# A change to a kernel

A Trainium2 kernel in raw Bass. Each change is traced through the code before it is run; then its result is given, and at the end why.

## The inputs

From the reference program:

~~~python
kernel_name = 'mk_metaformer_d4_conv_nhwc256_r4_f9f41d'
~~~

The reference program's inputs, by name, type and shape:

~~~text
x: float32 [2, 16, 16, 64]
L0_conv_in_proj_w: float32 [64, 256]
L0_conv_conv_w: float32 [128, 128, 3, 3]
L0_conv_conv_b: float32 [128]
L0_conv_xproj_w: float32 [192, 128]
L0_conv_dt_w: float32 [4, 128, 16]
L0_conv_dt_b: float32 [4, 128]
L0_conv_A_logs: float32 [4, 128, 16]
L0_conv_Ds: float32 [4, 128]
L0_conv_out_proj_w: float32 [128, 64]
L0_ffn_Wr: float32 [64, 8]
L0_ffn_br: float32 [8]
L0_ffn_ln_g: float32 [8, 64]
L0_ffn_ln_b: float32 [8, 64]
L0_ffn_W1: float32 [8, 64, 256]
L0_ffn_b1: float32 [8, 256]
L0_ffn_W2: float32 [8, 256, 64]
L0_ffn_b2: float32 [8, 64]
L1_conv_qkv_w: float32 [192, 64]
L1_conv_qkv_b: float32 [192]
L1_conv_proj_w: float32 [64, 64]
L1_conv_proj_b: float32 [64]
L1_conv_rpb: float32 [8, 13, 13]
L1_ffn_Wg: float32 [64, 8]
L1_ffn_bg: float32 [8]
L1_ffn_W1: float32 [8, 64, 256]
L1_ffn_b1: float32 [8, 256]
L1_ffn_W2: float32 [8, 256, 64]
L1_ffn_b2: float32 [8, 64]
L2_conv_W1: float32 [64, 16]
L2_conv_b1: float32 [16]
L2_conv_W2: float32 [16, 36]
L2_conv_b2: float32 [36]
L2_ffn_gate_w: float32 [64, 8]
L2_ffn_gate_b: float32 [8]
L2_ffn_w1: float32 [8, 64, 256]
L2_ffn_b1: float32 [8, 256]
L2_ffn_w2: float32 [8, 256, 64]
L2_ffn_b2: float32 [8, 64]
L3_conv_W: float32 [64, 64]
L3_ffn_gate_w: float32 [64, 16]
L3_ffn_gate_b: float32 [16]
L3_ffn_w1: float32 [16, 64, 128]
L3_ffn_w2: float32 [16, 64, 128]
L3_ffn_w3: float32 [16, 128, 64]
~~~

## The kernel

This version passes the check below. Parts that the changes do not touch are left out, as marked.

~~~python
from contextlib import ExitStack
import concourse.bass as bass
from concourse import mybir
import numpy as np
ALU = mybir.AluOpType
ACT = mybir.ActivationFunctionType
F32 = mybir.dt.float32
BF16 = mybir.dt.bfloat16
X_AXIS = mybir.AxisListType.X
P = 128
BATCH, SIDE, CH = 2, 16, 64
TOKENS = BATCH * SIDE * SIDE
TB = TOKENS // P
HALVES = P // CH
BANK = 512
BIG = 1.0e30
FLT_MAX = 3.4028234663852886e38
INNER, STATE, RANK, DIRS = 128, 16, 16, 4
TILE_CH = P // STATE
GROUPS = 4
PER_GROUP = 32 // TILE_CH
SEQ = SIDE * SIDE
PARTS = 3
PAIRS_PER_DIR = GROUPS * PER_GROUP // 2
PAIRS = DIRS * PAIRS_PER_DIR
HC_SLOTS = 4
PAD = SIDE + 2
HEADS, HEAD_CH, WIN = 8, 8, 7
KEY_ROWS = 11
KEYS = KEY_ROWS * SIDE
KEY_HALF = KEYS // 2
KEY_ROW0 = [0, 5]
UNITS = TB * HEADS
TAPS, INV_GROUPS, INV_HID = 9, 4, 16
TAP_BLOCKS = [(0, 1), (4, 5), (6, 7), (3, 2), (8,)]
CAPACITY = 80
E_OF = [8, 8, 8, 16]
HID_BLOCKS = [16, 16, 16, 16]
LN_OF_FFN = [1, 3, 5, 7]
EPS = [1e-6, 1e-5, 1e-6, 1e-5, 1e-6, 1e-5, 1e-6, 1e-5]
RING = 8
W1_CHUNKS = [(1, 0), (2, 0), (3, 0), (3, 2048)]
WARM_NORM = 16
LOG_FROM = 2.0 ** -6
LOG_C2, LOG_C1, LOG_C0 = 0.32755528, -1.5263569653, 3.0529197377
def build(nc, d, out):
    ctx = ExitStack()
    with ctx:
        def sb(name, shape, dt=F32):
            return ctx.enter_context(nc.sbuf_tensor(name, shape, dt))
        def sem(name):
            return ctx.enter_context(nc.semaphore(name))
        ps = ctx.enter_context(nc.psum_tensor("ps", [P, 8, BANK], F32))
        def bank(i):
            return ps[:, i, :]
        c32 = sb("c32", [P, C32_COLS])
        c16 = sb("c16", [P, C16_COLS], BF16)
        def k32(name):
            o, n = C32_AT[name]
            return c32[:, o:o + n]
        def k16(name):
            o, n = C16_AT[name]
            return c16[:, o:o + n]
        ident, anti, stack_i = k32("ident"), k32("anti"), k32("stack_i")
        to_scan, anti_to_scan = k32("to_scan"), k32("anti_to_scan")
        state_sum = k32("state_sum").rearrange("p (m c) -> p m c", c=32)
        tap_sum = k32("tap_sum").rearrange("p (r c) -> p r c", c=CH)
        window = k32("window").rearrange("p (q k) -> p q k", k=KEYS)
        ident16, tri16, ones16 = k16("ident"), k16("tri"), k16("ones")
        spread = k16("spread").rearrange("p (m c) -> p m c", c=P)
        spread_w = {8: k16("spread_w8").rearrange("p (m c) -> p m c", c=P),
# ... lines 72 to 76 left out
        def col(name, i=0):
            o = COLS_AT[name][0] + i
            return cols[:, o:o + 1]
        def colv(name):
            o, n = COLS_AT[name]
            return cols[:, o:o + n]
        def row(name):
            o, n = ROWS_AT[name]
            return rows[:, o:o + n]
        x = sb("x", [P, 9, TB, CH])
        xn = sb("xn", [P, TB, HALVES * CH])
        xt = sb("xt", [P, TOKENS])
        stats = sb("stats", [P, TB, 6])
        mv = sb("mv", [P, TB, 2])
# ... lines 91 to 110 left out
        def view(at, n):
            return arena[:, at:at + n]
# ... lines 113 to 132 left out
        zmax = view(14848, 2048).rearrange("p (k l) -> p k l", k=DIRS)
        zmin = [view(16896, 512)] + [xn.rearrange("p t c -> p (t c)"), xt[:], sb("zmin_3", [P, 512])[:]]
        gated = view(2560, 512)
        hid = view(0, RING * 512).rearrange("p (r l) -> p r l", r=RING)
# ... lines 137 to 145 left out
        x_rest = view(31368, 512)
        x_last = view(31880, 512)
        w2 = [sb("w2_0", [P, 16, CH])[:]] + [view(19456 + 1024 * f, 1024).rearrange("p (b c) -> p b c", c=CH) for f in range(3)]
        qf, kf = view(0, 512), view(512, 512)
# ... lines 150 to 164 left out
        wp = sb("wp", [P, TB, 48], BF16)
        wt = view(10752, 256).bitcast(BF16)[0:48]
        nan_a = view(11008, 256)
        nan_b, finite = view(23688, 256), view(23944, 256).bitcast(mybir.dt.uint32)
        mx = sb("mx", [P, UNITS]); nmx = sb("nmx", [P, UNITS]); rsum = sb("rsum", [P, UNITS]); rrec = sb("rrec", [P, UNITS])
        load = {n: sem("l_" + n) for n in LOADS}
        dve_step, pool_step = sem("dve_step"), sem("pool_step")
        var_ready, rstd_ready, ln_ready = sem("var_ready"), sem("rstd_ready"), sem("ln_ready")
        xt_padded, w_i2_padded = sem("xt_padded"), sem("w_i2_padded")
        xt_ps, xt_sb, resid = sem("xt_ps"), sem("xt_sb"), sem("resid")
        zeroed = sem("zeroed")
        zmax_ready, log_at_ready = sem("zmax_ready"), sem("log_at_ready")
        prep_ps, fdt_ps, aexp_ready, aneg_ready = sem("prep_ps"), sem("fdt_ps"), sem("aexp_ready"), sem("aneg_ready")
        fdt_sb, bias_seen, w1_scaled = sem("fdt_sb"), sem("bias_seen"), sem("w1_scaled")
        xi_ps, z_ps, xp_ready, conv_ps, u0_ready = sem("xi_ps"), sem("z_ps"), sem("xp_ready"), sem("conv_ps"), sem("u0_ready")
        zs_ready = sem("zs_ready")
        rev_ps, u_ready, dts_ps, delta_ready = sem("rev_ps"), sem("u_ready"), sem("dts_ps"), sem("delta_ready")
        delta_u_ready, rest_ready, rest_pool = [sem("delta_u_dve"), sem("delta_u_pool")], sem("rest_ready"), sem("rest_pool")
        abs_ready, z_ready, log_ready, z1_ready = sem("abs_ready"), sem("z_ready"), sem("log_ready"), sem("z1_ready")
        w_staged, w_rest, w_split = sem("w_staged"), sem("w_rest"), sem("w_split")
        x_rest_ready, x_last_ready, x_twice = sem("x_rest_ready"), sem("x_last_ready"), sem("x_twice")
        zmin_ready, u_back_ready = sem("zmin_ready"), sem("u_back_ready")
        b1f_ready, hc_last = sem("b1f_ready"), sem("hc_last")
# ... lines 188 to 204 left out
        def high(v2d):
            return v2d.bitcast(BF16).rearrange("p (l two) -> p l two", two=2)[:, :, 1]
        def tiles(v, n=TB):
            return v.rearrange("p (t e) -> p t e", t=n)
        def spread_last(v, n):
            return v.unsqueeze(2).to_broadcast([v.shape[0], v.shape[1], n])
        def probs_copy(eng, h, g):
            eng.wait_ge(pt_ps, 2 * h + g + 1)
            if h >= 2:
                eng.wait_ge(pv, h - 1)
            src, dst = bank(5 + g)[0:KEY_HALF], pt[:, 2 * (h % 2) + g]
            if g == 0:
                eng.activation(dst, src, ACT.Copy).then_inc(pt_sb[0], 1)
            else:
                eng.tensor_copy(dst, src).then_inc(pt_sb[1], 1)
        pt_sb = [sem("pt_sb_act"), sem("pt_sb_dve")]
        qz_ready = [sem("qz_ready_dve"), sem("qz_ready_act")]
        def columns_first(v):
            return v.rearrange("p (b h w) -> p b w h", b=2, h=SIDE)
        def grid(v):
            return v.rearrange("p (b h w) -> p b h w", b=2, h=SIDE)
        def delta_u(eng, k):
            on = int(k > 0)
            if k:
                eng.wait_ge(u_ready, 1)
                eng.wait_ge(u_back_ready, 2)
            eng.wait_ge(delta_ready, k + 1)
            eng.tensor_tensor(dd[:, k, 1], dd[:, k, 0], u[:, k], ALU.mult).then_inc(delta_u_ready[on], 1)
        def lost(eng, k):
            eng.wait_ge(z1_ready, k + 1)
            eng.tensor_tensor(z1[k], zmax[:, k], z1[k], ALU.subtract).then_inc(lost_ready, 1)
        def log1p(eng, k):
            on = int(k > 0)
            eng.wait_ge(lost_ready, k + 1)
            eng.wait_ge(log_ready, k + 1)
            eng.tensor_tensor(z1[k], z1[k], dd[:, k, 1], ALU.add).then_inc(log1p_ready[on], 1)
        pair_tiles = [[(2 * (i % 2) + s, (i % PAIRS_PER_DIR) // 2) for s in range(2)] for i in range(PAIRS)]
        @block.sync
        def _(sp):
            def get(name, dst, src):
                sp.dma_start(dst, src).then_inc(load[name], 16)
            get("x", x[:, 0], d["x"].rearrange("(t p) c -> p t c", p=P))
            get("c32", c32[:], d["c32"])
            get("cols", cols[:], d["cols"])
            get("w_in", w_in, d["w_in"])
            get("alog", alog, d["alog"])
            get("w_xdt", w_xdt, d["w_xdt"])
            get("w_dt", w_dt, d["w_dt"])
            get("w_conv", w_conv, d["w_conv"])
            get("w_bc", w_bc[:], d["w_bc"])
            get("c16", c16[:], d["c16"])
            get("rows", rows[:], d["rows"].partition_broadcast(P))
            get("w1_0", w1[CH:P, :], d["w1_0"])
            def stack(k):
                if k == 1:
                    sp.wait_ge(lost_ready, DIRS)
                    sp.wait_ge(log_ready, DIRS)
                if k >= 2:
                    sp.wait_ge(dspread, 2 * PAIRS_PER_DIR * (k - 1))
                    sp.wait_ge(uspread, PAIRS_PER_DIR * (k - 1))
                for part in range(PARTS):
                    if part == 0:
                        sp.wait_ge(delta_u_ready[k > 0], max(k, 1))
                    else:
                        sp.wait_ge(rest_ready, 2 * k + part)
                    if part == 2 and k:
                        sp.wait_ge(rest_pool, k)
                    src = dd[:, k] if part == 0 else res[:, k % 2, part - 1]
                    sp.dma_start(stk[32 * part:32 * part + 32, k % 2], src).then_inc(stacked[k % 2], 16)
            get("w_out", w_out[:], d["w_out"])
            for f in range(4):
                get(f"wr_{f}", wr[f][:], d[f"wr_{f}"])
            stack(0)
            get("w2_0", w2[0], d["w2_0"])
            get("rpb", bias[:], d["rpb"])
            stack(1)
            get("w_qk", w_qk[:], d["w_qk"])
            get("w_v", w_v[:], d["w_v"])
            get("w_pr", w_pr[:], d["w_pr"])
            stack(2)
            get("w_i1", w_i1[:], d["w_i1"])
            sp.wait_ge(w_i2_padded, 1)
            get("w_i2", w_i2[0:INV_HID + 1], d["w_i2"])
            get("w_pt", w_pt[:], d["w_pt"])
            stack(3)
            sp.wait_ge(sum_done, PAIRS // 2)
            for c, (f, first) in enumerate(W1_CHUNKS):
                if c:
                    sp.wait_ge(w_split, 2 * c)
                for half in range(2):
                    sp.dma_start(stage[CH * half:CH * half + CH], d[f"w1_{f}"][:, first:first + 2048]).then_inc(w_staged, 16)
                if f > c:
                    get(f"w2_{f}", w2[f], d[f"w2_{f}"])
            sp.wait_ge(resid, 8)
            sp.dma_start(out.rearrange("(t p) c -> p t c", p=P), x[:, 8]).then_inc(stored, 16)
            sp.wait_ge(stored, 16)
        @block.gpsimd
        def _(pool):
            def rsqrt(n):
                w = 2 if n == 1 else 1
                pool.wait_ge(var_ready, n + 1)
                pool.tensor_tensor(rstd[:, 0:w], ve[:, 0:w], mhalf[:, 0:w], ALU.pow).then_inc(rstd_ready, 1)
            pool.memset(mhalf[:], -0.5).then_inc(pool_step, 1)
            pool.memset(idle[:], 0.0).then_inc(pool_step, 1)
            pool.memset(xt[:], 0.0).then_inc(xt_padded, 1)
            pool.memset(xp, 0.0).then_inc(zeroed, 1)
            pool.memset(da.rearrange("p b s (i l) -> p (b s i) l", l=SEQ)[:, :, 0:1], 0.0).then_inc(zeroed, 1)
            pool.memset(log_from[:], LOG_FROM).then_inc(zeroed, 1)
            pool.wait_ge(pool_step, 1)
# ... lines 314 to 324 left out
            for i in range(PAIRS - 1):
# ... lines 326 to 332 left out
                pool.wait_ge(scan_done, i + 1)
                c_all = bc[:, k, 1].unsqueeze(1).to_broadcast([P, 2, 2 * SEQ])
                pool.tensor_tensor(hc[:, i % HC_SLOTS], hs[:, i % 2], c_all, ALU.mult).then_inc(hc_done, 1)
                if k < DIRS - 1 and i % PAIRS_PER_DIR == 0:
# ... lines 337 to 341 left out
            def weight_rest(c, step):
                if step == 0:
                    pool.wait_ge(w_staged, 32 * (c + 1))
                else:
                    pool.wait_ge(w_split, 2 * c + 1)
                w = stage[CH:P]
                pool.tensor_tensor(w, w, high(w), ALU.subtract).then_inc(w_rest, 1)
                pool.wait_ge(w_rest, 2 * c + step + 1)
# ... lines 350 to 371 left out
                if n == 2:
                    for h in range(HEADS):
                        pool.wait_ge(inverse, h + 1)
                        w = pr[:, TB * (h % 4):TB * (h % 4) + TB]
                        pool.tensor_tensor(w, w, spread_last(rrec[:, TB * h:TB * h + TB], KEYS), ALU.mult).then_inc(normed, 1)
        @block.scalar
        def _(act):
            act.wait_ge(xt_padded, 1)
            def turned(n):
                act.wait_ge(xt_ps, n + 1)
                m = P if n % 2 else CH
                act.activation(xt[0:m], bank(0)[0:m], ACT.Copy).then_inc(xt_sb, 1)
                if n in (3, 5, 7):
                    act.activation(x_last[CH:P], bank(0)[CH:P], ACT.Copy).then_inc(x_twice, 1)
            act.preload_act_table(ACT.Silu)
            turned(0)
            act.wait_ge(z_ps, 1)
            act.activation(zs, bank(2), ACT.Silu).then_inc(zs_ready, 1)
            act.wait_ge(load["cols"], 16)
            act.wait_ge(conv_ps, 1)
            act.activation(u[:, 0], bank(3), ACT.Silu, bias=col("conv_b")).then_inc(u0_ready, 1)
            act.preload_act_table_set("natural_log_exp_and_others")
            act.wait_ge(zeroed, 3)
            act.activation(log_at[:], log_from[:], ACT.Ln, bias=1.0).then_inc(log_at_ready, 1)
            def bc_copy(q):
                act.wait_ge(bc_ps, q + 1)
                if q == 4:
                    act.wait_ge(conv_ps, 1)
                act.activation(bc[:, q // 2, q % 2], bank(7), ACT.Copy).then_inc(bc_sb, 1)
            def log_of(k):
                act.wait_ge(zmax_ready, k + 1)
                act.activation(dd[:, k, 1], zmax[:, k], ACT.Ln, bias=1.0).then_inc(log_ready, 1)
            for k in range(DIRS):
# ... lines 405 to 411 left out
                if k == 1:
# ... lines 413 to 415 left out
                    act.wait_ge(aexp_ready, 1)
                    act.activation(aneg[:], aexp[:], ACT.Copy, scale=-1.0).then_inc(aneg_ready, 1)
            act.wait_ge(rev_ps, 1)
            act.activation(u[:, 1], bank(5), ACT.Copy).then_inc(u_back_ready, 1)
            act.activation(grid(u[:, 3]), columns_first(bank(5)), ACT.Copy).then_inc(u_back_ready, 1)
            bc_copy(1)
            for k in range(1, DIRS):
                log_of(k)
            for i in range(PAIRS):
# ... lines 425 to 430 left out
                for s, (g, m) in enumerate(pair_tiles[i]):
                    act.wait_ge(dspread, 2 * i + s + 1)
                    q = 16 * k + PER_GROUP * g + m
                    act.activation(da[:, i % 2, s].rearrange("p (b l) -> p b l", b=2)[:, :, 1:SEQ],
                                   bank(s).rearrange("p (b l) -> p b l", b=2)[:, :, 1:SEQ],
                                   ACT.Exp, scale=aneg[:, q:q + 1]).then_inc(exp_done, 1)
                if k < DIRS - 1 and ii in (3, 5):
                    bc_copy(2 * (k + 1) + (ii == 5))
            def weight_split(c, step):
                f, first = W1_CHUNKS[c]
                act.wait_ge(w_rest, 2 * c + step + 1)
                act.activation(w1_parts[f][step][:, first:first + 2048], high(stage), ACT.Copy).then_inc(w_split, 1)
            def experts(f, func):
                base, base_w = 16 * f, 4 * f
                if f == 2:
                    act.wait_ge(gap, f + 1)
                    act.activation(ex[:, 0:32], dl[:, 0:32], ACT.Exp).then_inc(gap_act, 1)
                for j in range(16):
                    act.wait_ge(hid_ps, base + j + 1)
                    if j >= RING:
                        act.wait_ge(y_ready, base_w + (j - RING) // 4 + 1)
                    p, q = divmod(j, 4)
                    blk = 4 * p + 2 * (q % 2) + q // 2
                    b1 = b1f[:, blk:blk + 1] if f == 0 else col(f"b1_{f}", blk)
                    act.activation(hid[:, j % RING], bank(1 + j % 4), func, bias=b1).then_inc(hid_ready, 1)
                    if f < 2 and j in (4, 12):
                        weight_split(f, j // 12)
                    if f == 2 and j in (1, 11):
                        weight_split(2 + j // 11, 1 - j // 11)
                    if j == 2 and f < 2:
                        act.wait_ge(gap, f + 1)
                        act.activation(th[:], m2[:], ACT.Tanh, scale=-0.5).then_inc(gap_act, 1)
                    if j % 4 == 3 and j > 3:
                        weight_copy(base_w, p - 1)
                weight_copy(base_w, 3)
            def weight_copy(base_w, p):
                act.wait_ge(wb_ps, base_w + p + 1)
                act.activation(wb[:, p], bank(7), ACT.Copy).then_inc(wb_sb, 1)
            act.wait_ge(bias_seen, 1)
            for e in range(8):
                o = w1[CH:P, 2 * e * P:(2 * e + 2) * P]
                last = act.activation(o, o, ACT.Copy, scale=col("ln_g", e)[CH:P])
            last.then_inc(w1_scaled, 1)
            act.preload_act_table(ACT.Gelu)
            turned(1)
            act.wait_ge(b1f_ready, 1)
            experts(0, ACT.Gelu)
            act.preload_act_table(ACT.Exp)
            turned(2)
            act.wait_ge(qk_ps, 1)
            act.activation(qf, bank(1), ACT.Identity, bias=col("q_b")).then_inc(q_sb, 1)
            act.wait_ge(q_sb, 1)
            for h in range(1, HEADS, 2):
                act.activation(qz[:, h], qf, ACT.Copy, scale=head_mask[:, h:h + 1]).then_inc(qz_ready[1], 1)
            for h in range(HEADS):
                act.wait_ge(negmax, h + 1)
# ... lines 487 to 494 left out
            probs_copy(act, HEADS - 1, 0)
            act.wait_ge(pv, 8)
            act.activation(at[:, 1], bank(7), ACT.Copy).then_inc(at_sb, 1)
            act.preload_act_table(ACT.Gelu)
            turned(3)
            experts(1, ACT.Gelu)
            act.preload_act_table(ACT.Exp)
            turned(4)
            act.wait_ge(zeroed, 6)
            act.wait_ge(xt_sb, 5)
            act.activation(xpp[0:CH, :, 1:SIDE + 1, 1:SIDE + 1],
                           xt[0:CH].rearrange("p (b h w) -> p b h w", b=2, h=SIDE), ACT.Copy).then_inc(pad_ready, 1)
            act.wait_ge(ih_ps, 1)
            act.activation(ih[0:INV_HID], bank(1)[0:INV_HID], ACT.Identity,
                           bias=col("b_i1")[0:INV_HID]).then_inc(ih_sb, 1)
            weight_split(2, 0)
            turned(5)
            experts(2, ACT.Relu)
            weight_split(3, 1)
            act.preload_act_table(ACT.Silu)
            turned(6)
            turned(7)
            for j in range(16):
                act.wait_ge(hid_ps, 48 + j + 1)
# ... lines 519 to 527 left out
            weight_copy(12, 7)
        @block.tensor
        def _(pe):
            def keep_warm(n, b=5):
                for _ in range(n):
                    pe.matmul(bank(b), idle[:, 0:P], idle[:], start=True, stop=True)
            def turn(n):
                if n:
                    keep_warm(WARM_NORM)
                if n:
                    pe.wait_ge(xt_sb, n)
                m = P if n % 2 else CH
                for t in range(TB):
                    pe.wait_ge(ln_ready, TB * n + t + 1)
                    last = pe.transpose(bank(0)[0:m, t * P:(t + 1) * P], xn[:, t, 0:m], ident)
                last.then_inc(xt_ps, 1)
            def got(*names):
                for n in names:
                    pe.wait_ge(load[n], 16)
            pe.wait_ge(pool_step, 2)
            keep_warm(12)
            got("c32", "alog", "w_xdt", "w_dt")
            pe.transpose(bank(4)[:, 0:64], alog, ident[0:64, 0:64]).then_inc(prep_ps, 1)
            for k in range(DIRS):
                last = pe.matmul(bank(5)[:, k * P:(k + 1) * P], w_xdt[:, k], w_dt[:, k], start=True, stop=True)
            last.then_inc(fdt_ps, 1)
            turn(0)
            got("w_in")
            pe.wait_ge(xt_sb, 1)
            pe.wait_ge(xt_padded, 1)
            pe.matmul(bank(1), w_in[:, 0:INNER], xt[:], start=True, stop=True).then_inc(xi_ps, 1)
            pe.matmul(bank(2), w_in[:, INNER:], xt[:], start=True, stop=True).then_inc(z_ps, 1)
            got("w_conv")
            pe.wait_ge(xp_ready, 1)
            for s in range(TAPS):
                dy, dx = divmod(s, 3)
                last = pe.matmul(bank(3), w_conv[:, s], xp[:, :, dy:dy + SIDE, dx:dx + SIDE],
                                 start=(s == 0), stop=(s == TAPS - 1))
# ... lines 566 to 568 left out
            def dts(k):
                pe.matmul(bank(k), w_fdt[:, k], u[:, 0 if k < 2 else 2], start=True, stop=True).then_inc(dts_ps, 1)
            def bc_mm(q):
                if q:
                    pe.wait_ge(bc_sb, q)
                pe.matmul(bank(7), w_bc[:, q // 2, q % 2], u[:, 0 if q < 4 else 2], start=True, stop=True).then_inc(bc_ps, 1)
# ... lines 575 to 609 left out
            def sum_states(q):
                if q == PAIRS // 2 - 1:
                    pe.wait_ge(hc_done, PAIRS - 1)
                    pe.wait_ge(hc_last, 1)
                else:
                    pe.wait_ge(hc_done, 2 * q + 2)
                for i in (2 * q, 2 * q + 1):
                    for s, (g, m) in enumerate(pair_tiles[i]):
                        last = pe.matmul(ps[32 * g:32 * g + 32, 6, :], state_sum[:, m], hc[:, i % HC_SLOTS, s],
                                         start=False, stop=(q == PAIRS // 2 - 1), skip_group_check=True)
                last.then_inc(sum_done, 1)
# ... lines 621 to 641 left out
            def experts(f):
                n, e_n = LN_OF_FFN[f], E_OF[f]
                pairs = e_n // 2
                base, base_w = 16 * f, 4 * f
                got(f"wr_{f}", f"w2_{f}")
                if f == 0:
                    got("w1_0")
                else:
                    pe.wait_ge(w_split, (0, 2, 4, 8)[f])
                turn(n)
                pe.wait_ge(xt_sb, n + 1)
                for t in range(TB):
                    last = pe.matmul(bank(7)[:, t * e_n:(t + 1) * e_n], xt[:, t * P:(t + 1) * P], wr[f][:], start=True, stop=True)
                last.then_inc(logits, 1)
                if f == 0:
                    pe.wait_ge(w1_scaled, 1)
                per = 16 // pairs
                def products(wanted):
                    for part in range(PARTS):
                        if part == 1:
                            pe.wait_ge(x_rest_ready, f)
                        if part == 2:
                            pe.wait_ge(x_last_ready, f)
                            pe.wait_ge(x_twice, f)
                        for b, blk in wanted:
                            last = pe.matmul(bank(b), w1_parts[f][part // 2][:, blk * P:(blk + 1) * P],
                                             high((xt[:], x_rest, x_last)[part]), start=(part == 0), stop=(part == PARTS - 1),
                                             skip_group_check=True)
                            if part == PARTS - 1 and (f < 3 or b % 2 == 0):
                                last.then_inc(hid_ps, 1)
                def hidden(p):
                    if f and p == 0:
                        if f < 3:
                            products([(1 + q, 2 * (q % 2) + q // 2) for q in range(4)])
                        else:
                            products([(1 + 2 * j + h, 16 * h + j) for j in range(2) for h in range(2)])
                        return
                    for q in range(per):
                        j = per * p + q
                        if f < 3:
# ... lines 682 to 686 left out
                            else:
                                pe.matmul(bank(1 + j % 4), w1[:, blk * P:(blk + 1) * P], xt[:], start=True, stop=True)\
                                  .then_inc(hid_ps, 1)
                        else:
# ... lines 691 to 693 left out
                def down(p):
                    if p >= 2:
                        pe.wait_ge(comb, base_w + p - 1)
                    for q in range(per):
                        j = per * p + q
                        blk = 4 * p + 2 * (q % 2) + q // 2 if f < 3 else j
                        pe.wait_ge(hid_ready, base + j + 1)
                        o = CH * (q % 2)
                        last = pe.matmul(ps[o:o + CH, 5 + p % 2, :], w2[f][:, blk], hid[:, j % RING],
                                         start=(q < 2), stop=(q >= per - 2), skip_group_check=True)
                    last.then_inc(y_ready, 1)
                def weights(p):
                    if p == 0:
                        pe.wait_ge(w_ready, f + 1)
                        for t in range(TB):
                            last = pe.transpose(bank(7).bitcast(BF16)[0:PARTS * e_n, t * P:(t + 1) * P],
                                                wp[:, t, 0:PARTS * e_n], ident16)
                        last.then_inc(wt_ps, 1)
                        pe.wait_ge(wt_sb, f + 1)
                    elif p:
                        pe.wait_ge(wb_sb, base_w + p)
                    pe.matmul(bank(7), spread_w[e_n][0:PARTS * e_n, p], wt[0:PARTS * e_n, :], start=True, stop=True).then_inc(wb_ps, 1)
# ... lines 716 to 735 left out
                              start=(t == 0), stop=False, skip_group_check=True)
                pe.wait_ge(comb, base_w + pairs)
                for t in range(TB):
                    last = pe.matmul(bank(0)[:, t * CH:(t + 1) * CH], tmp[:, (pairs - 1) % 2, t * P:(t + 1) * P], stack_i,
                                     start=False, stop=(t == TB - 1), skip_group_check=True)
                last.then_inc(out_ps, 1)
            experts(0)
            got("w_qk", "w_v", "w_pr")
            turn(2)
            pe.wait_ge(xt_sb, 3)
            for a in range(2):
                pe.matmul(bank(1 + a), w_qk[:, a], xt[:], start=True, stop=True).then_inc(qk_ps, 1)
            for t in range(TB):
                for kb in range(2):
                    k0 = (t // 2) * SEQ + KEY_ROW0[t % 2] * SIDE + kb * KEY_HALF
                    last = pe.matmul(bank(5)[0:KEY_HALF, (2 * t + kb) * CH:(2 * t + kb + 1) * CH],
                                     xt[:, k0:k0 + KEY_HALF], w_v[:], start=True, stop=True)
            last.then_inc(v_ps, 1)
            def scores(h):
                pe.wait_ge(qz_ready[h % 2], h // 2 + 1)
                if h >= 2:
                    pe.wait_ge(masked, TB * (h - 2) + TB)
                for t in range(TB):
                    unit = TB * h + t
                    k0 = (t // 2) * SEQ + KEY_ROW0[t % 2] * SIDE
                    o = 256 * (unit % 2)
                    last = pe.matmul(bank(1 + (unit // 2) % 4)[:, o:o + KEYS], qz[:, h, t * P:(t + 1) * P],
                                     kf[:, k0:k0 + KEYS], start=True, stop=True)
                    if t % 2:
                        last.then_inc(score, 1)
            def probs_turn(h):
                pe.wait_ge(normed, h + 1)
                for g in range(2):
                    if h:
                        pe.wait_ge(pt_sb[g], h)
                    for w in range(2):
                        for kb in range(2):
                            o = (2 * w + kb) * P
                            last = pe.transpose(bank(5 + g)[0:KEY_HALF, o:o + P],
                                                pr[:, (TB * h + 2 * g + w) % 16, kb * KEY_HALF:(kb + 1) * KEY_HALF], ident)
                    last.then_inc(pt_ps, 1)
            def values(h):
                o = 32 * (h % 4)
                for g in range(2):
                    pe.wait_ge(pt_sb[g], h + 1)
                    for w in range(2):
                        t = 2 * g + w
                        for kb in range(2):
                            last = pe.matmul(ps[o:o + 32, 7 * (h // 4), t * P:(t + 1) * P],
                                             vz[:, 2 * t + kb, h], pt[:, 2 * (h % 2) + g, (2 * w + kb) * P:(2 * w + kb + 1) * P],
                                             start=(kb == 0), stop=(kb == 1))
                last.then_inc(pv, 1)
# ... lines 788 to 799 left out
            pe.wait_ge(at_sb, 2)
            for t in range(TB):
                for a in range(2):
                    last = pe.matmul(bank(1)[:, t * CH:(t + 1) * CH], at[:, a, t * P:(t + 1) * P], w_pr[:, a],
                                     start=(a == 0), stop=(a == 1))
            last.then_inc(apr_ps, 1)
            experts(1)
            got("w_i1", "w_i2")
            turn(4)
            pe.wait_ge(xt_sb, 5)
            pe.matmul(bank(1)[0:INV_HID], w_i1[:], xt[:], start=True, stop=True).then_inc(ih_ps, 1)
            keep_warm(4)
            pe.wait_ge(ih_sb, 1)
            for r in range(5):
                m = P if r < 4 else CH
                pe.matmul(bank(2 + r)[0:m], w_i2[:, r, 0:m], ih, start=True, stop=True).then_inc(wq_ps, 1)
            keep_warm(8, 1)
            pe.wait_ge(prod_ready, 5)
            for t in range(TB):
                for r in range(5):
                    m = P if r < 4 else CH
                    last = pe.matmul(bank(7)[:, t * CH:(t + 1) * CH], prod[0:m, r, t * P:(t + 1) * P], tap_sum[0:m, r],
                                     start=(r == 0), stop=(r == 4))
            last.then_inc(inv_ps, 1)
            experts(2)
            got("w_pt")
            turn(6)
            pe.wait_ge(xt_sb, 7)
            for t in range(TB):
                last = pe.matmul(bank(1)[:, t * CH:(t + 1) * CH], xt[:, t * P:(t + 1) * P], w_pt[:], start=True, stop=True)
            last.then_inc(proj_ps, 1)
            experts(3)
        @block.vector
        def _(dve):
            steps = [0]
            def mark(ins):
                steps[0] += 1
                ins.then_inc(dve_step, 1)
            def settle():
                dve.wait_ge(dve_step, steps[0])
            def link(ins):
                mark(ins)
                settle()
            def norm(n):
                src = x[:, n]
                if n == 0:
                    dve.wait_ge(load["x"], 16)
                else:
                    dve.wait_ge(resid, n)
                for t in range(TB):
                    mark(dve.bn_stats(stats[:, t], src[:, t]))
                settle()
                for t in range(TB):
                    mark(dve.bn_aggr(mv[:, t], stats[:, t]))
                settle()
                if n == 1:
                    link(dve.tensor_scalar(ve[:, 0], mv[:, :, 1], EPS[n], None, ALU.add))
                    link(dve.reciprocal(sq[:], ve[:, 0]))
                    link(dve.tensor_tensor(sq[:], sq[:], mv[:, :, 1], ALU.mult))
                    dve.tensor_scalar(ve[:, 1], sq[:], EPS[1], None, ALU.add).then_inc(var_ready, 1)
                else:
                    dve.tensor_scalar(ve[:, 0], mv[:, :, 1], EPS[n], None, ALU.add).then_inc(var_ready, 1)
                dve.wait_ge(rstd_ready, n + 1)
                if n == 1:
                    link(dve.tensor_tensor(rstd[:, 1], rstd[:, 0], rstd[:, 1], ALU.mult))
                for t in range(TB):
                    w = 2 if n in (3, 5, 7) else 1
                    last = dve.tensor_scalar(xn[:, t, 0:w * CH].rearrange("p (w c) -> p w c", c=CH),
                                             src[:, t].unsqueeze(1).to_broadcast([P, w, CH]),
                                             mv[:, t, 0:1], rstd[:, 0, t:t + 1], ALU.subtract, ALU.mult)
                    if n == 1:
                        last = dve.tensor_scalar(xn[:, t, CH:P], src[:, t], mv[:, t, 0:1], rstd[:, 1, t:t + 1],
                                                 ALU.subtract, ALU.mult)
                    last.then_inc(ln_ready, 1)
            norm(0)
            dve.wait_ge(zeroed, 1)
            dve.wait_ge(xi_ps, 1)
            dve.tensor_copy(xp[:, :, 1:SIDE + 1, 1:SIDE + 1],
                            bank(1).rearrange("p (b h w) -> p b h w", b=2, h=SIDE)).then_inc(xp_ready, 1)
            dve.wait_ge(fdt_ps, 1)
            dve.tensor_copy(w_fdt.rearrange("p k c -> p (k c)"), bank(5)).then_inc(fdt_sb, 1)
            dve.wait_ge(load["cols"], 16)
            dve.wait_ge(load["c32"], 16)
            for a in range(2):
# ... lines 884 to 891 left out
            def part(k, r):
                if k >= 2 and r == 0:
                    dve.wait_ge(stacked[k % 2], 16 * PARTS)
                if r == 0:
                    dve.wait_ge(delta_u_ready[k > 0], max(k, 1))
                else:
                    dve.wait_ge(rest_ready, 2 * k + 1)
                halves = slice(0, 2) if r == 0 or k == 0 else slice(1, 2)
                src = (dd[:, k] if r == 0 else res[:, k % 2, 0])[:, halves].rearrange("p v l -> p (v l)")
                dve.tensor_tensor(res[:, k % 2, r, halves].rearrange("p v l -> p (v l)"), src, high(src), ALU.subtract)\
                   .then_inc(rest_ready, 1)
            def bounded(k):
                dve.wait_ge(z_ready, k + 1)
                dve.tensor_scalar(zmax[:, k], z_[k], LOG_FROM, None, ALU.max).then_inc(zmax_ready, 1)
                if k == 0:
                    mark(dve.tensor_scalar(zmin[k], z_[k], LOG_FROM, None, ALU.min))
                dve.wait_ge(zmax_ready, k + 1)
                dve.tensor_scalar(z1[k], zmax[:, k], 1.0, -1.0, ALU.add, ALU.add).then_inc(z1_ready, 1)
            def small_log(k):
                if k:
                    dve.wait_ge(zmin_ready, k)
                else:
                    settle()
                link(dve.scalar_tensor_tensor(out=z_[k], in0=zmin[k], scalar=LOG_C1, in1=zmin[k],
                                              op0=ALU.add, op1=ALU.mult))
                link(dve.scalar_tensor_tensor(out=z_[k], in0=z_[k], scalar=LOG_C0, in1=zmin[k],
                                              op0=ALU.add, op1=ALU.mult))
            def delta(k):
                dve.wait_ge(log1p_ready[k > 0], max(k, 1))
                dve.wait_ge(relu_ready, k + 1)
                dve.wait_ge(log_at_ready, 1)
                link(dve.scalar_tensor_tensor(out=z1[k], in0=z1[k], scalar=log_at[:], in1=dd[:, k, 0],
                                              op0=ALU.subtract, op1=ALU.add))
                dve.scalar_tensor_tensor(out=dd[:, k, 0], in0=z_[k], scalar=LOG_C2, in1=z1[k],
                                         op0=ALU.mult, op1=ALU.add).then_inc(delta_ready, 1)
# ... lines 927 to 938 left out
            def times_b(i):
                dve.wait_ge(uspread, i + 1)
                if i % PAIRS_PER_DIR == 0:
                    dve.wait_ge(bc_sb, 2 * (i // PAIRS_PER_DIR) + 1)
                b_all = bc[:, i // PAIRS_PER_DIR, 0].unsqueeze(1).to_broadcast([P, 2, 2 * SEQ])
                if i >= 2:
                    dve.wait_ge(scan_done, i - 1)
                dve.tensor_tensor(ub[:, i % 2], ps[:, 2 + 2 * (i % 2):4 + 2 * (i % 2), :], b_all, ALU.mult).then_inc(mul_done, 1)
# ... lines 947 to 971 left out
            dve.wait_ge(sum_done, (PAIRS - 1 - HC_SLOTS) // 2 + 1)
            c_all = bc[:, DIRS - 1, 1].unsqueeze(1).to_broadcast([P, 2, 2 * SEQ])
            dve.tensor_tensor(hc[:, (PAIRS - 1) % HC_SLOTS], hs[:, (PAIRS - 1) % 2], c_all, ALU.mult).then_inc(hc_last, 1)
            dve.wait_ge(sum_done, PAIRS // 2)
            dve.wait_ge(zs_ready, 1)
            dve.tensor_tensor(gated, bank(6), zs, ALU.mult).then_inc(gated_ready, 1)
            def add(n, src, sem_, count):
                dve.wait_ge(sem_, count)
                dve.tensor_tensor(x[:, n + 1], x[:, n], src.rearrange("p (t c) -> p t c", t=TB), ALU.add)\
                   .then_inc(resid, 1)
            add(0, bank(1)[:, 0:TB * CH], proj_ps, 1)
            def split_input(f):
                dve.wait_ge(xt_sb, LN_OF_FFN[f] + 1)
                dve.tensor_tensor(x_rest, xt[:], high(xt[:]), ALU.subtract).then_inc(x_rest_ready, 1)
                dve.wait_ge(x_rest_ready, f)
                dve.tensor_tensor(x_last[0:CH], x_rest[0:CH], high(x_rest[0:CH]), ALU.subtract).then_inc(x_last_ready, 1)
            def gate_muls(f, *blocks):
                if f == 3:
                    for j in blocks:
                        gate_mul(j)
            def router(f):
                e_n = E_OF[f]
# ... lines 994 to 1040 left out
            def combine(f, p):
                base_w, pairs = 4 * f, E_OF[f] // 2
                dve.wait_ge(wb_sb, base_w + p + 1)
                dve.wait_ge(y_ready, base_w + p + 1)
                o = acc if p == 0 else tmp[:, p % 2]
                b2 = col(f"b2_{f}", p) if f < 3 else 0.0
                dve.scalar_tensor_tensor(out=o, in0=bank(5 + p % 2), scalar=b2, in1=wb[:, p],
                                         op0=ALU.add, op1=ALU.mult).then_inc(comb, 1)
                if 0 < p < pairs - 1:
                    dve.wait_ge(comb, base_w + p + 1)
                    last = dve.tensor_tensor(acc, acc, tmp[:, p % 2], ALU.add)
                    if p == pairs - 2:
                        last.then_inc(acc_ready, 1)
                    else:
                        link(last)
            def finish(f):
                n = LN_OF_FFN[f]
                if f < 2 or f == 3:
                    add(n, bank(0)[:, 0:TB * CH], out_ps, f + 1)
                    return
                dve.wait_ge(out_ps, f + 1)
                y = bank(0)[:, 0:TB * CH]
                mark(dve.tensor_scalar(nan_a, y, FLT_MAX, 1.0e4, ALU.is_gt, ALU.mult))
                mark(dve.tensor_scalar(nan_b, y, -FLT_MAX, -1.0e4, ALU.is_lt, ALU.mult))
                link(dve.tensor_scalar(finite, y, 0.0, 0.0, ALU.mult, ALU.is_equal))
                link(dve.tensor_tensor(nan_a, nan_a, nan_b, ALU.add))
                link(dve.copy_predicated(nan_a, finite, y))
                dve.tensor_tensor(x[:, n + 1], x[:, n], nan_a.rearrange("p (t c) -> p t c", t=TB), ALU.add).then_inc(resid, 1)
            norm(1)
            router(0)
# ... lines 1071 to 1088 left out
            def inverse_sums(h):
                dve.wait_ge(prob, TB * h + TB)
                dve.reciprocal(rrec[:, TB * h:TB * h + TB], rsum[:, TB * h:TB * h + TB]).then_inc(inverse, 1)
# ... lines 1092 to 1113 left out
            settle()
            dve.tensor_tensor(x[:, 3], xb, bank(1)[:, 0:256].rearrange("p (t c) -> p t c", t=TB), ALU.add).then_inc(resid, 1)
            norm(3)
            split_input(1)
            router(1)
            for p in range(4):
                combine(1, p)
            finish(1)
            norm(4)
            dve.wait_ge(xt_sb, 5)
            dve.wait_ge(zeroed, 6)
            dve.tensor_copy(xpp[CH:P, :, 1:SIDE + 1, 0:SIDE],
                            xt[0:CH].rearrange("p (b h w) -> p b h w", b=2, h=SIDE)).then_inc(pad_ready, 1)
            dve.wait_ge(pad_ready, 2)
            for r, taps in enumerate(TAP_BLOCKS):
                dve.wait_ge(wq_ps, r + 1)
                whole = len(taps) == 2 and taps[1] == taps[0] + 1
                for half, tap in enumerate(taps[:1] if whole else taps):
                    dy, dx = divmod(tap, 3)
# ... lines 1133 to 1148 left out
            def gate_mul(j):
                dve.wait_ge(gate_ready, j + 1)
                if j >= RING:
                    dve.wait_ge(y_ready, 12 + (j - RING) // 2 + 1)
                dve.tensor_tensor(hid[:, j % RING], gate[:, j % 2], bank(2 + 2 * (j % 2)), ALU.mult).then_inc(hid_ready, 1)
# ... lines 1154 to 1160 left out
def _places(sizes):
    at, o = {}, 0
    for n, s in sizes:
        at[n] = (o, s)
        o += s
    return at, o
C32_AT, C32_COLS = _places([("ident", P), ("anti", P), ("to_scan", P), ("anti_to_scan", P), ("stack_i", CH), ("state_sum", PER_GROUP * 32),
                            ("tap_sum", 5 * CH), ("window", 2 * KEYS), ("head_mask", HEADS), ("rank8", TB * 8), ("rank16", TB * 16)])
C16_AT, C16_COLS = _places([("ident", P), ("tri", P), ("ones", P), ("spread", PER_GROUP * P),
                            ("spread_w8", 4 * P), ("spread_w16", 8 * P)])
COLS_AT, COLS_N = _places([("conv_b", 1), ("dt_b", 4), ("ds", 4), ("b1_0", 16), ("b1_1", 16), ("b1_2", 16),
                           ("b2_0", 4), ("b2_1", 4), ("b2_2", 4), ("q_b", 1), ("k_b", 1), ("b_i1", 1),
                           ("ln_g", 8), ("ln_b", 8)])
ROWS_AT, ROWS_N = _places([("br_0", 32), ("br_1", 32), ("br_2", 32), ("br_3", 64), ("v_b", CH), ("pr_b", CH)])
LOADS = ["x", "c32", "c16", "cols", "rows", "w_in", "alog", "w_xdt", "w_dt", "w_conv", "w_bc", "w_out", "rpb",
         "w_qk", "w_v", "w_pr", "w_i1", "w_i2", "w_pt"] + [f"{a}_{f}" for a in ("w1", "w2", "wr") for f in range(4)]
ARENA = 27136 + (HC_SLOTS + 2) * 1024
def scan_order():
    i = np.arange(INNER)
    return GROUPS * (i % 32) + i // 32
def tap_rows():
    rows = np.full((5, P), -1)
    for r, taps in enumerate(TAP_BLOCKS):
        for half, tap in enumerate(taps):
            rows[r, CH * half:CH * half + CH] = tap * CH + np.arange(CH)
    return rows
def constants():
# ... lines 1188 to 1193 left out
    c["stack_i"][:] = np.tile(np.eye(CH), (2, 1))
# ... lines 1195 to 1210 left out
    c["rank8"][:] = np.tile(8 - np.arange(8), TB)
    c["rank16"][:] = np.tile(16 - np.arange(16), TB)
# ... lines 1213 to 1228 left out
def lay_out(a):
    def rows_to(w, n=P):
        return np.concatenate([w, np.zeros((n - w.shape[0], *w.shape[1:]), w.dtype)], 0)
# ... lines 1232 to 1241 left out
    o["w_bc"] = np.stack([np.stack([np.tile(xproj[half * (k // 2) + 2 * RANK + 2 * STATE * v + STATE * (k % 2):][:STATE].T, (1, TILE_CH))
# ... lines 1243 to 1263 left out
    o["w_qk"] = rows_to(np.stack([np.tile(qkv[CH * w:CH * (w + 1)].T, (1, 2)) for w in range(2)], 1))
# ... lines 1265 to 1282 left out
    c["q_b"][:, 0], c["k_b"][:, 0] = np.tile(qkv_b[0:CH], 2), np.tile(qkv_b[CH:2 * CH], 2)
# ... lines 1284 to 1287 left out
    r = [np.tile(a[n], TB) for n in ("L0_ffn_br", "L1_ffn_bg", "L2_ffn_gate_b", "L3_ffn_gate_b")]
    o["rows"] = np.concatenate([*r, qkv_b[2 * CH:], a["L1_conv_proj_b"]])
    return {n: np.ascontiguousarray(v) for n, v in o.items()}
def kernel(**inputs):
    import concourse.bacc as bacc
    from concourse.bass_utils import run_bass_kernel_spmd
    arrays = lay_out({n: np.asarray(v) for n, v in inputs.items()})
    nc = bacc.Bacc("TRN2", target_bir_lowering=False, num_devices=1)
    d = {n: nc.dram_tensor("in_" + n, v.shape, mybir.dt.from_np(v.dtype), kind="ExternalInput").ap()
         for n, v in arrays.items()}
    out = nc.dram_tensor("out", (TOKENS, CH), F32, kind="ExternalOutput").ap()
    build(nc, d, out)
    r = run_bass_kernel_spmd(nc, [{"in_" + n: v for n, v in arrays.items()}], core_ids=[0])
    return r.results[0]["out"].reshape(BATCH, SIDE, SIDE, CH)
~~~

## The check

Each version is built for the chip and then run in the instruction-level simulator with its race detector on. The run must end, and the outputs must be finite and agree with the reference within bounds. A version can fail by a data race, a semaphore race, a deadlock, NaN or inf, wrong values, a read of memory that it has not written, or a refusal by the build. The simulator fills memory that was never written with NaN and refuses most reads of bytes that still belong to an earlier tile.

## Change 1, to the kernel above

~~~diff
--- before.py
+++ after.py
@@ -171,7 +171,7 @@
         dve_step, pool_step = sem("dve_step"), sem("pool_step")
         var_ready, rstd_ready, ln_ready = sem("var_ready"), sem("rstd_ready"), sem("ln_ready")
         xt_padded, w_i2_padded = sem("xt_padded"), sem("w_i2_padded")
-        xt_ps, xt_sb, resid = sem("xt_ps"), sem("xt_sb"), sem("resid")
+        xt_ps, xt_sb, resid = sem("xt_ps"), [sem("xt_sb_act"), sem("xt_sb_dve")], sem("resid")
         zeroed = sem("zeroed")
         zmax_ready, log_at_ready = sem("zmax_ready"), sem("log_at_ready")
         prep_ps, fdt_ps, aexp_ready, aneg_ready = sem("prep_ps"), sem("fdt_ps"), sem("aexp_ready"), sem("aneg_ready")
@@ -378,11 +378,13 @@
         def _(act):
             act.wait_ge(xt_padded, 1)
             def turned(n):
-                act.wait_ge(xt_ps, n + 1)
                 m = P if n % 2 else CH
-                act.activation(xt[0:m], bank(0)[0:m], ACT.Copy).then_inc(xt_sb, 1)
+                act.wait_ge(xt_ps, 2 * n + 1)
+                act.activation(xt[0:m, 0:SEQ], bank(0)[0:m, 0:SEQ], ACT.Copy).then_inc(xt_sb[0], 1)
                 if n in (3, 5, 7):
-                    act.activation(x_last[CH:P], bank(0)[CH:P], ACT.Copy).then_inc(x_twice, 1)
+                    act.activation(x_last[CH:P, 0:SEQ], bank(0)[CH:P, 0:SEQ], ACT.Copy).then_inc(x_twice, 1)
+                    act.wait_ge(xt_sb[1], n + 1)
+                    act.activation(x_last[CH:P, SEQ:], bank(1)[CH:P, 0:SEQ], ACT.Copy).then_inc(x_twice, 1)
             act.preload_act_table(ACT.Silu)
             turned(0)
             act.wait_ge(z_ps, 1)
@@ -501,7 +503,8 @@
             act.preload_act_table(ACT.Exp)
             turned(4)
             act.wait_ge(zeroed, 6)
-            act.wait_ge(xt_sb, 5)
+            act.wait_ge(xt_sb[0], 5)
+            act.wait_ge(xt_sb[1], 5)
             act.activation(xpp[0:CH, :, 1:SIDE + 1, 1:SIDE + 1],
                            xt[0:CH].rearrange("p (b h w) -> p b h w", b=2, h=SIDE), ACT.Copy).then_inc(pad_ready, 1)
             act.wait_ge(ih_ps, 1)
@@ -534,13 +537,16 @@
             def turn(n):
                 if n:
                     keep_warm(WARM_NORM)
-                if n:
-                    pe.wait_ge(xt_sb, n)
+                    turned(n - 1)
                 m = P if n % 2 else CH
                 for t in range(TB):
                     pe.wait_ge(ln_ready, TB * n + t + 1)
-                    last = pe.transpose(bank(0)[0:m, t * P:(t + 1) * P], xn[:, t, 0:m], ident)
-                last.then_inc(xt_ps, 1)
+                    last = pe.transpose(bank(t // 2)[0:m, (t % 2) * P:(t % 2 + 1) * P], xn[:, t, 0:m], ident)
+                    if t % 2:
+                        last.then_inc(xt_ps, 1)
+            def turned(n):
+                for side in range(2):
+                    pe.wait_ge(xt_sb[side], n + 1)
             def got(*names):
                 for n in names:
                     pe.wait_ge(load[n], 16)
@@ -553,7 +559,7 @@
             last.then_inc(fdt_ps, 1)
             turn(0)
             got("w_in")
-            pe.wait_ge(xt_sb, 1)
+            turned(0)
             pe.wait_ge(xt_padded, 1)
             pe.matmul(bank(1), w_in[:, 0:INNER], xt[:], start=True, stop=True).then_inc(xi_ps, 1)
             pe.matmul(bank(2), w_in[:, INNER:], xt[:], start=True, stop=True).then_inc(z_ps, 1)
@@ -649,7 +655,7 @@
                 else:
                     pe.wait_ge(w_split, (0, 2, 4, 8)[f])
                 turn(n)
-                pe.wait_ge(xt_sb, n + 1)
+                turned(n)
                 for t in range(TB):
                     last = pe.matmul(bank(7)[:, t * e_n:(t + 1) * e_n], xt[:, t * P:(t + 1) * P], wr[f][:], start=True, stop=True)
                 last.then_inc(logits, 1)
@@ -662,7 +668,7 @@
                             pe.wait_ge(x_rest_ready, f)
                         if part == 2:
                             pe.wait_ge(x_last_ready, f)
-                            pe.wait_ge(x_twice, f)
+                            pe.wait_ge(x_twice, 2 * f)
                         for b, blk in wanted:
                             last = pe.matmul(bank(b), w1_parts[f][part // 2][:, blk * P:(blk + 1) * P],
                                              high((xt[:], x_rest, x_last)[part]), start=(part == 0), stop=(part == PARTS - 1),
@@ -742,7 +748,7 @@
             experts(0)
             got("w_qk", "w_v", "w_pr")
             turn(2)
-            pe.wait_ge(xt_sb, 3)
+            turned(2)
             for a in range(2):
                 pe.matmul(bank(1 + a), w_qk[:, a], xt[:], start=True, stop=True).then_inc(qk_ps, 1)
             for t in range(TB):
@@ -806,7 +812,7 @@
             experts(1)
             got("w_i1", "w_i2")
             turn(4)
-            pe.wait_ge(xt_sb, 5)
+            turned(4)
             pe.matmul(bank(1)[0:INV_HID], w_i1[:], xt[:], start=True, stop=True).then_inc(ih_ps, 1)
             keep_warm(4)
             pe.wait_ge(ih_sb, 1)
@@ -824,7 +830,7 @@
             experts(2)
             got("w_pt")
             turn(6)
-            pe.wait_ge(xt_sb, 7)
+            turned(6)
             for t in range(TB):
                 last = pe.matmul(bank(1)[:, t * CH:(t + 1) * CH], xt[:, t * P:(t + 1) * P], w_pt[:], start=True, stop=True)
             last.then_inc(proj_ps, 1)
@@ -871,6 +877,9 @@
                         last = dve.tensor_scalar(xn[:, t, CH:P], src[:, t], mv[:, t, 0:1], rstd[:, 1, t:t + 1],
                                                  ALU.subtract, ALU.mult)
                     last.then_inc(ln_ready, 1)
+                m = P if n % 2 else CH
+                dve.wait_ge(xt_ps, 2 * n + 2)
+                dve.tensor_copy(xt[0:m, SEQ:], bank(1)[0:m, 0:SEQ]).then_inc(xt_sb[1], 1)
             norm(0)
             dve.wait_ge(zeroed, 1)
             dve.wait_ge(xi_ps, 1)
@@ -981,7 +990,8 @@
                    .then_inc(resid, 1)
             add(0, bank(1)[:, 0:TB * CH], proj_ps, 1)
             def split_input(f):
-                dve.wait_ge(xt_sb, LN_OF_FFN[f] + 1)
+                dve.wait_ge(xt_sb[0], LN_OF_FFN[f] + 1)
+                dve.wait_ge(xt_sb[1], LN_OF_FFN[f] + 1)
                 dve.tensor_tensor(x_rest, xt[:], high(xt[:]), ALU.subtract).then_inc(x_rest_ready, 1)
                 dve.wait_ge(x_rest_ready, f)
                 dve.tensor_tensor(x_last[0:CH], x_rest[0:CH], high(x_rest[0:CH]), ALU.subtract).then_inc(x_last_ready, 1)
@@ -1120,7 +1130,8 @@
                 combine(1, p)
             finish(1)
             norm(4)
-            dve.wait_ge(xt_sb, 5)
+            dve.wait_ge(xt_sb[0], 5)
+            dve.wait_ge(xt_sb[1], 5)
             dve.wait_ge(zeroed, 6)
             dve.tensor_copy(xpp[CH:P, :, 1:SIDE + 1, 0:SIDE],
                             xt[0:CH].rearrange("p (b h w) -> p b h w", b=2, h=SIDE)).then_inc(pad_ready, 1)
~~~

### Trace

1. Hunks in order.
 - `xt_sb` becomes a list of an ACT and a DVE semaphore.
 - ACT `turned(n)` waits `xt_ps >= 2n+1`, copies only bank 0 columns 0:256 into `xt[0:m, 0:SEQ]`, and for n = 3, 5, 7 fills `x_last[CH:P]` from bank 0 and, after `xt_sb[1] >= n+1`, from `bank(1)[CH:P, 0:SEQ]`. `x_twice` rises by 2 per turn.
 - The ACT `xpp` copy waits on both semaphores.
 - PE `turn` waits on both, then writes t = 0, 1 to bank 0 and t = 2, 3 to bank 1, with two `xt_ps` increments. A PE helper `turned` is added.
 - Five other PE waits use the helper, and `x_twice` is awaited at `2 * f`.
 - DVE `norm(n)` ends with a wait for `xt_ps >= 2n+2` and a copy of bank 1 into `xt[0:m, SEQ:]`.
 - `split_input` and the DVE `xpp` copy wait on both.

2. Counts. Turn n leaves `xt_ps` at 2n+2: n = 0 gives 1 then 2; n = 3 gives 7 then 8; n = 7 gives 15 then 16. ACT waits 2n+1 and DVE 2n+2. All increments come from PE, whose matmuls, by the Trainium skill's TensorE page, start and complete in program order. Each `xt_sb` half has one incrementing engine. `x_twice` after n = 3, 5, 7 is 2, 4, 6, equal to `2 * f` for f = 1, 2, 3. No count is off.

3. Shapes and legality. `bank(1)[0:m, 0:SEQ]` is [64 or 128, 256] fp32, and `xt[0:m, SEQ:]` is the same shape. t = 2 writes bank 1 columns 0:128 and t = 3 columns 128:256, which are tokens 256:512. VectorE may read PSUM and write SBUF. The helper named `turned` inside the PE block is defined before its first call runs, because `turn(0)` comes after both definitions.

4. Could `norm` now block DVE for ever? At n = 7 PE reaches `turn(7)` after `pe.wait_ge(w_split, 8)`. Those splits come from ACT, with their last one, `weight_split(3, 1)`, before `turned(6)`, and they need Pool and sync only. At n = 1 `turn(1)` needs only loads and `turned(0)`. At n = 3 `w_split >= 2` comes from ACT's experts(0). In no printed case does PE need a later DVE instruction before the transposes, so no cycle appears.

5. Is bank 1 free when `turn(n)` writes it? Before n = 1 its last reader is `add(0, bank(1)...)`, which raises `resid` and so precedes `norm(1)` and `ln_ready`. Before n = 3 DVE itself reads bank 1 in `dve.tensor_tensor(x[:, 3], xb, bank(1)...)`, again followed by `resid`. Before n = 5 ACT's read into `ih` has raised `ih_sb`, on which PE waits, and `keep_warm(8, 1)` is PE's own. Expert reads of bank 1 by ACT raise `hid_ready`, which `down` awaits. The entry into bank 1 is ordered where the lines are printed.

6. First trip, n = 0: who else writes `xt`? Pool's `pool.memset(xt[:], 0.0).then_inc(xt_padded, 1)` covers all of it. ACT and PE wait for `xt_padded`; the new DVE copy has no such wait. An indirect path exists: `xt_ps` needs `ln_ready`, which needs `rstd_ready`, whose Pool instruction follows the memset. The Trainium skill says each Q7 core works in order through its share and that an instruction completes only when all eight are done, which favours an order in practice. Whether that counts as an order for the detector is not certain, so this access is only a possible fault.

7. Who reads bank 1 after `turn(n)`? For n = 0, 1, 2, 4 and 6 only the DVE copy does, and it raises `xt_sb[1]`. PE awaits both halves through `turned(n)` before its next write to bank 1: the `xi` matmul at n = 0, the hidden products at n = 1, `w_qk` at n = 2, `w_i1` at n = 4 and `w_pt` at n = 6. These close.

8. For n = 3, 5, 7 there is a second reader: `act.activation(x_last[CH:P, SEQ:], bank(1)[CH:P, 0:SEQ], ACT.Copy).then_inc(x_twice, 1)`. It starts only after `act.wait_ge(xt_sb[1], n + 1)`. When may PE next write bank 1? In experts(1), `turn(3)` is followed by `turned(3)`, that is `xt_sb[0] >= 4` and `xt_sb[1] >= 4`. Four router matmuls into bank 7 follow. Then `hidden(0)` with f = 1 calls `products([(1 + q, ...) for q in range(4)])`.

9. In `products`, part 0 has no wait at all. Its first matmul goes to `bank(1)` with `start=True` over all 128 partitions and 512 columns. The wait `pe.wait_ge(x_twice, 2 * f)` belongs to part 2, after bank 1 has been written by parts 0 and 1. Thus `xt_sb[1] = 4` releases both the ACT read of bank 1 and, through four short matmuls, the PE write of bank 1.

10. Can some left-out line lie between and order them? The printed `hidden` goes straight to `products`. The order of calls inside `experts` is partly left out, but `weights(0)` cannot supply the edge at f = 1: ACT's `gap_act` is raised at j = 2, after ACT has waited for `hid_ps`, so the hidden products must precede a weight path that uses that gate. No printed PE wait before part 0 covers `x_twice`. In the earlier kernel this read was of bank 0, which the products do not touch; moving half of it to bank 1 leaves it without a guard.

11. Same trips later: f = 2 again uses banks 1 to 4, and f = 3 uses `1 + 2 * j + h`, whose first value is 1. The unordered pair recurs each time. The Trainium skill's PSUM page also counts a TensorE write beside a ScalarE read of one bank and quadrant as a collision, and quadrants 2 and 3 are shared here. If PE wins, `x_last[64:128, 256:512]` takes products instead of inputs.

12. Weighing. Counts, shapes and liveness hold. The Pool memset against the DVE copy at n = 0 is possible and of the same class. The ACT read of bank 1 against part 0 of `products` has no ordering on any schedule, and it is met at experts(1). The forecast is a data race on PSUM bank 1, ahead of any comparison of values.

Verdict before the run: it fails with a data race (chance of passing: 5 in 100).

### Result

The version failed with a data race.

~~~text
PsumBankConflict: PSUM bank conflict (core 0): PE WRITE(ps) and the earlier Activation READ(ps) both use PSUM bank 1, partitions 64-95, and nothing orders them: the earlier instruction is Activation instruction #178 and engine PE is only synchronized with Activation instructions through #176.
Prior Instruction I-721 : ACT Activation wait:S[xt_sb_dve]>=4 out=[dt.float32@arena_set+2162056:[[33280, 64], [1, 256]]] in=[dt.float32@ps_set+262656:[[4096, 64], [1, 256]], 0, 1, 0] func=ActivationFunctionType.Copy  update:S[x_twice]++1
Current Instruction I-1761 :  PE Matmult out=[dt.float32@ps_set+512:[[4096, 128], [1, 512]]] in=[dt.bfloat16@xt_set+1:[[1024, 128], [2, 512]], dt.bfloat16@arena_set+22528:[[66560, 128], [1, 128]]] start_tensor_calc=True stop_tensor_calc=False tile_size=(128, 128) tile_position=(0, 0) 
~~~

## Trying a fix

Steps 8 to 10 found it: Activation #178 (I-721), released by `xt_sb_dve` >= 4, reads bank 1; PE's I-1761 is part 0 of `products`, synchronized only through #176. The `x_twice` wait must precede part 0, which covers f = 1, 2 and 3.

~~~diff
--- before.py
+++ after.py
@@ -664,4 +664,5 @@
                 per = 16 // pairs
                 def products(wanted):
+                    pe.wait_ge(x_twice, 2 * f)
                     for part in range(PARTS):
                         if part == 1:
@@ -669,5 +670,4 @@
                         if part == 2:
                             pe.wait_ge(x_last_ready, f)
-                            pe.wait_ge(x_twice, 2 * f)
                         for b, blk in wanted:
                             last = pe.matmul(bank(b), w1_parts[f][part // 2][:, blk * P:(blk + 1) * P],
~~~

`x_twice` reaches 2, 4 and 6 only after ACT's second copy, so PE enters bank 1 after that read for every f, and part 2 stays covered. ACT's copy needs only `xt_sb[1]`, which PE has already awaited, so no cycle arises. The first run passed n = 0, so the memset of step 6 was accepted. A later fault in left-out lines of layers 2 and 3 remains the main risk. Chance of passing: 88 in 100.

The patched version passed the check.

The run confirms that nothing else printed or left out fails the check; the patched version was not run on a chip. The patch cures the fault: PE's first write of bank 1 now follows ACT's read. It gives up the overlap of parts 0 and 1 with both `x_last` copies. "must precede part 0" is too strong: only the first matmul into `bank(1)` must follow ACT's read, so part 0's matmuls into the other banks could go before the wait.

## Why change 1 failed

The message and the Trainium skill's PSUM page give the rule: two engines on one bank and quadrant need an order. In the passing kernel ACT read bank 0, which `products` does not write, so a wait at part 2 was enough. A chip could be harmed too, where the two overlap in time: the page measures TensorE-write with ScalarE-read as a `PSUM_COLLISION`, with wrong data read.

The trace in hindsight. The forecast was right. Steps 8 and 9 decided it: the second reader, and the unguarded part 0.

Step 4 is false twice. It says the splits "need Pool and sync only", but sync first waits `sp.wait_ge(sum_done, PAIRS // 2)`, raised by PE, and six of the eight splits sit in ACT's expert loops, which wait on `hid_ps`. It says "`turn(1)` needs only loads and `turned(0)`", but `turn(1)` also waits `ln_ready` 5 to 8. No cycle follows: the patched version ends.

Step 11's "The unordered pair recurs each time" was not shown, since the failing run stopped at f = 1. At f = 2 `gap_act` is raised after the `x_last` reads, so an edge through the left-out `router` and call order is not excluded.

The access that step 6 doubts is unchanged in the patched version, so the checker accepts it.

To carry over. When a transpose image moves to another PSUM bank, list every reader of that bank and check that the next write to it is ordered after each of them, directly or through other waits, not merely after the first copy out.
